# A change to a kernel

A Trainium2 kernel in raw Bass for eight cores. Each change is traced through the code before it is run; then its result is given, and at the end why.

## The inputs

From the reference program:

~~~python
kernel_name = 'mk_prb_d1_jaxref_1024_9348d3'
~~~

The reference program's inputs, by name, type and shape, before any split over the cores:

~~~text
L0_attn_h_t: float32 [8, 2048, 1024]
L0_attn_W_DQ: float32 [1024, 32]
L0_attn_b_DQ: float32 [32]
L0_attn_W_UQ: float32 [32, 1024]
L0_attn_b_UQ: float32 [1024]
L0_attn_W_DKV: float32 [1024, 32]
L0_attn_b_DKV: float32 [32]
L0_attn_W_UK: float32 [32, 1024]
L0_attn_b_UK: float32 [1024]
L0_attn_W_UV: float32 [32, 1024]
L0_attn_b_UV: float32 [1024]
L0_attn_W_QR: float32 [32, 256]
L0_attn_b_QR: float32 [256]
L0_attn_W_KR: float32 [1024, 32]
L0_attn_b_KR: float32 [32]
L0_attn_W_O: float32 [1024, 1024]
L0_attn_b_O: float32 [1024]
L0_ffn_router_w: float32 [8, 1024]
L0_ffn_router_b: float32 [8]
L0_ffn_temperature: float32 [1]
L0_ffn_wg: float32 [8, 1024, 2048]
L0_ffn_wp: float32 [8, 1024, 2048]
L0_ffn_wo: float32 [8, 2048, 1024]
~~~

## The kernel

This version passes the check below. Parts that the changes do not touch are left out, as marked.

~~~python
import math
import contextlib
import numpy as np
import ml_dtypes
import concourse.bass as bass
import concourse.mybir as mybir
F32 = mybir.dt.float32
BF16 = mybir.dt.bfloat16
F16 = mybir.dt.float16
I32 = mybir.dt.int32
AF = mybir.ActivationFunctionType
ALU = mybir.AluOpType
AX = mybir.AxisListType
D = 1024
# ... lines 15 to 18 left out
E = 8
FF = 2048
EPS = 1e-5
SC = 1.0 / math.sqrt(DK + DHR)
CAP = 544
# ... lines 24 to 36 stand in the diff
             + ["t_pre", "t_tr", "t_pj", "t_tm", "t_q", "t_s", "t_pv", "t_uz", "t_gt", "t_wp",
# ... lines 38 to 44 stand in the diff
GPOS = {"A1": 0, "A2": 1, "P1": 2, "P2": 3, "A3": 4, "P3": 5, "A4": 6}
GLEN = 7
A5POS = 3 * GLEN
RKPOS = A5POS + 10
LSPOS = RKPOS + 6
def gate_steps(n):
    out = []
    if n < 3 * GLEN:
        for nm, o in GPOS.items():
            if n % GLEN == o:
                out.append((nm, n // GLEN))
    if n == A5POS:
        out.append(("A5", 0))
    if n == RKPOS:
        out.append(("RK", 0))
    if n == LSPOS:
        out.append(("LS", 0))
# ... lines 62 to 64 left out
    nv = len([x for x in V_TILES if x <= i])
    return nv, i + 1 - nv
UNIT_OF = {_e: _e + 1 for _e in range(7)}
# ... lines 68 to 73 stand in the diff
    if e not in UNIT_OF:
        return []
    return list(range(K1 if e == 0 else 0, 16))
def next_unit(e):
    return UNIT_OF.get(e + 1)
def projected(e, ft):
    if e % 2 == 0 or ft not in YFT:
        return []
    i = 4 * (e // 2) + 2 * YFT.index(ft)
    return [i, i + 1]
def plan():
    where, before, last, order = {}, {}, {}, [0, 1, 2, 3]
    def use(u, allowed):
        k = [x for x in order if x in allowed][0]
        order.remove(k)
        order.append(k)
# ... lines 90 to 108 left out
        for ft in range(16):
# ... lines 110 to 127 left out
def freed(use):
# ... lines 129 to 143 left out
    if k == "LS":
        return "v_ls", 3
# ... lines 146 to 151 left out
    if k == "G":
        return "s_relu", 16 * i + use[2] + 1
    if k == "P":
        return "v_h", 16 * i + use[2] + 1
    if JORD[use[2]] == 4:
        return "v_er", 2 * i + 1
    return "v_ea", 5 * i + use[2] + 1
def build_nc(T):
    NT = T // 128
    NB = T // 512
    WHERE, BEFORE = plan()
    nc = bass.Bass("TRN2", target_bir_lowering=False)
    dx = nc.dram_tensor("x", [T, D], F32, kind="ExternalInput").ap()
    dy = nc.dram_tensor("y", [T, D], F32, kind="ExternalOutput").ap()
    dw = {}
    for nm, shp in [("wo_attn", [H * DK, D]), ("wg", [E, D, FF]), ("wp", [E, D, FF]), ("wexp", [E, FF, D]),
# ... lines 168 to 177 stand in the diff
        for nm, shp, dt in [
            ("cb", [128, 512], BF16), ("cf", [128, KW], F32), ("tok", [128, NT, 1], F32), ("io", [128, 5], F16), ("rb16", [128, 2 * NT], F16),
            ("wcat", [128, 8, 104], BF16),
            ("rbB", [128, 8], F32), ("tmpB", [128, 4], F32), ("epsc", [128, 1], F32),
            ("P96", [128, T], BF16), ("kk2", [128, T], BF16), ("ckt", [128, NT, 32], BF16),
            ("Gt", [128, 8, 64], BF16), ("gcst", [128, 8], BF16), ("wpr", [128, 2, D], BF16), ("c0", [1, D], BF16),
            ("qt", [128, 2, 2, 512], BF16), ("Eb", [128, 4, 1024], BF16),
            ("ucp", [128, 512], F32), ("zcp", [128, 512], F32), ("rz", [128, 512], F32),
# ... lines 186 to 193 stand in the diff
            ("rl", [128, 2, CAP], BF16),
        ]:
            S[nm] = en(nc.sbuf_tensor("s_" + nm, shp, dt)).ap()
        pb = en(nc.psum_tensor("psum8", [128, 4096], F32)).ap()
        pbf = pb.bitcast(BF16)
        m = {s: en(nc.semaphore("sem_" + s)) for s in SEM_NAMES}
# ... lines 200 to 202 left out
        for q, nm in enumerate(("eyeb", "onesb", "ltri")):
            S[nm] = S["cb"][:, q * 128:(q + 1) * 128]
        iob = S["cb"][:, 384:512]
        S["eyef"], S["onesf"] = S["cf"][:, KI:KI + 128], S["cf"][:, KO:KO + 128]
        S["ec"] = S["cf"][:, KE:KE + 24].rearrange("p (k e) -> p k e", k=3)
        S["bcat"] = S["cf"][0:96, KB:KB + 1]
# ... lines 209 to 217 stand in the diff
        xbk = [S["xT"][:, :, 0:512], S["Eb"].rearrange("p a b -> p (a b)")[:, 0:4096].rearrange(
            "p (c t) -> p c t", c=8)]
        pre = S["yg"].rearrange("p a b -> p (a b)").bitcast(BF16)
# ... lines 221 to 224 left out
        lav = S["la"].rearrange("p (i e) -> p i e", e=8)
        gexv = S["gex"].rearrange("p (i e) -> p i e", e=8)
# ... lines 227 to 230 left out
        oh1 = S["oh"][:, 0, :].rearrange("p (i e) -> p i e", e=8)
        oh2 = S["oh"][:, 1, :].rearrange("p (i e) -> p i e", e=8)
        obh = S["yg"].rearrange("p a b -> p (a b)").bitcast(F16)[:, 0:4096].rearrange("p (b j) -> p b j", j=32)
# ... lines 234 to 237 left out
        rT = S["yg"].rearrange("p a b -> p (a b)")[0:8, 2560:3072]
        gk = S["gk"].rearrange("p (i e) -> p i e", e=8)
        rgx = ring[:, 0, :].bitcast(F32).rearrange("p (s d) -> p s d", s=2)
        rxn = ring[:, 1, 0:D]
# ... lines 242 to 244 left out
        rzr = ring[:, 1, D:2 * D]
        rrl = ring[:, 1, 3 * D:3 * D + 512]
        rqs, rcs = ring[:, 9, 0:128], ring[:, 9, 128:256]
        rE, rET = ring[:, 10, 0:T], ring[:, 10, T:2 * T].rearrange("p (k q) -> p k q", k=NT)
# ... lines 249 to 258 left out
        def _(q):
# ... lines 260 to 263 left out
            q.dma_start(out=S["cb"], in_=dw["pb"]).then_inc(m["qc"], 16)
            q.dma_start(out=S["cf"], in_=dw["pk"][:, 0:KW]).then_inc(m["qc2"], 16)
            q.dma_start(out=wst, in_=dw["pk"][:, KW:KF].rearrange("p (k w) -> p k w", k=3)).then_inc(m["qc2"], 16)
            for i in range(2, XSLOTS):
                load_x(i)
# ... lines 269 to 280 stand in the diff
                    i = 4 * b + k
                    q.dma_start(out=yg[k], in_=dy[i * 128:(i + 1) * 128, :]).then_inc(m["al%d" % k], 16)
                for k in range(4):
                    i = 4 * b + k
                    q.wait_ge(m["v_y"], i + 1)
                    q.dma_start(out=dy[i * 128:(i + 1) * 128, :], in_=yg[k]).then_inc(m["as"], 16)
            q.wait_ge(m["yi"], 16 * NT)
            q.wait_ge(m["as"], 16 * NT)
            q.wait_ge(m["sc"], 80 * E)
            q.wait_ge(m["v_fl"], 1)
            bad = q.value_load(S["fl"][0:1, 1:2])
            with q.If(bad > 0):
                q.wait_ge(m["r_sl"], 8)
                q.dma_start(out=dxs2.rearrange("(j p) d -> p j d", p=128),
                            in_=rzr.unsqueeze(1).broadcast_to([128, E * REG // 128, D])).then_inc(m["r_z"], 16)
# ... lines 296 to 300 left out
                for b in range(E * 4):
# ... lines 302 to 305 left out
                    for j in range(4):
                        n = 4 * b + j
                        q.wait_ge(m["r_so"], n + 1)
                        q.dma_start(out=dor2[n * 128:(n + 1) * 128, :], in_=S["yg"][:, 0, :]).then_inc(m["r_st"], 16)
                for i in range(NT):
# ... lines 311 to 314 left out
                    q.dma_start(out=dy[i * 128:(i + 1) * 128, :], in_=rgx[:, 0, :]).then_inc(m["r_y"], 16)
                q.wait_ge(m["r_y"], 16 * NT)
        @block.gpsimd
        def _(g):
            g.memset(warm, 0.0).then_inc(m["p_wm"], 1)
            g.dma_start(out=pre[0:33, 0:4096], in_=dw["pw"]).then_inc(m["qk"], 16)
            g.dma_start(out=S["c0"], in_=dw["bo"].rearrange("(o d) -> o d", o=1)).then_inc(m["qk"], 16)
            g.dma_start(out=S["Gt"][64:97, :, 32:64], in_=dw["pq"].rearrange("p (h c) -> p h c", h=8)).then_inc(m["qk"], 16)
            def load_w(e, i):
                w = NW * e + i
                dst = ring[:, w % NW, :]
                if i < 8:
                    hf, gp, ch = i // 4, (i % 4) // 2, i % 2
                    if e >= 1:
                        g.wait_ge(m["t_p" if gp else "t_g"], 16 * (e - 1) + 8 * hf + 8)
                    src = dw["wp" if gp else "wg"][e, :, hf * 1024:(hf + 1) * 1024]
                    g.dma_start(out=dst.rearrange("p (c f) -> p c f", c=4),
                                in_=src.rearrange("(p c) f -> p c f", c=8)[:, 4 * ch:4 * ch + 4, :]).then_inc(m["w%d" % i], 16)
                else:
                    k = i - 8
                    if e >= 1:
                        if k < 3:
                            g.wait_ge(m["t_wf"], 3 * (e - 1) + k + 1)
                        else:
                            g.wait_ge(m["t_o"], 5 * e)
# ... lines 340 to 370 stand in the diff
                        g.wait_ge(m["yg%d" % j], 16 * (e + 1))
                g.wait_ge(m["v_ea"], 5 * e + q + 1)
                j = JORD[q]
                r = 128 if j < 4 else 32
                off = bass.IndirectOffsetOnAxis(ap=S["lsts"][0:r, 5 * e + j:5 * e + j + 1], axis=0)
                g.indirect_dma_start(out=dy, out_offset=off, in_=yg[j][0:r, :], in_offset=None,
                                     bounds_check=T - 1, oob_is_err=False).then_inc(m["sc"], 16)
            for i in range(NT):
                g.wait_ge(m["s_xn"], i + 1)
                g.tensor_scalar(xin[:, i % XSLOTS, :], xin[:, i % XSLOTS, :], S["rsd"][:, i, 1:2], S["nmr"][:, i:i + 1],
                                ALU.mult, ALU.add).then_inc(m["p_r"], 1)
                if i == 0:
                    g.wait_ge(m["qc"], 16)
                    g.tensor_copy(iobj, iob.unsqueeze(2).broadcast_to([128, 128, 32])).then_inc(m["p_mv"], 1)
                if i == 12:
                    g.wait_ge(m["x3"], 32)
                    load_w(0, 0)
                    load_w(0, 1)
            g.wait_ge(m["w0"], 16)
            load_w(0, 2)
            g.wait_ge(m["w1"], 16)
            load_w(0, 3)
            g.wait_ge(m["w2"], 16)
            g.wait_ge(m["yi"], 16 * NT)
            load_w(0, 4)
            load_w(0, 5)
            g.wait_ge(m["t_pj"], NB)
            g.wait_ge(m["v_tk"], 1)
            g.wait_ge(m["v_t"], 18)
            g.tensor_tensor(oev.rearrange("p (k i) e -> p k i e", k=2),
                            S["oh"].rearrange("p k (i e) -> p k i e", e=8),
                            S["tok"].unsqueeze(1).broadcast_to([128, 2, NT, 8]), ALU.mult).then_inc(m["p_mv"], 1)
            g.wait_ge(m["p_mv"], 2)
            g.wait_ge(m["v_g"], 40)
            g.tensor_tensor(obv[:, 0:NT, :].rearrange("p j (e a) -> p j e a", a=5),
# ... lines 406 to 431 stand in the diff
                if e + 1 < E:
                    for i in range(8, NW):
                        load_w(e + 1, i)
            g.wait_ge(m["v_fl"], 1)
            bad = g.value_load(S["fl"][0:1, 1:2])
            with g.If(bad > 0):
                g.wait_ge(m["r_z"], 16)
                for i in range(NT):
                    g.wait_ge(m["r_xn"], i + 1)
                    for k in range(2):
                        g.indirect_dma_start(out=dxs2, out_offset=bass.IndirectOffsetOnAxis(ap=rsl[:, k, i:i + 1], axis=0),
                                             in_=rxn, in_offset=None).then_inc(m["r_sc"], 16)
                for b in range(E * 4):
# ... lines 445 to 458 left out
                g.wait_ge(m["r_st"], 16 * E * 16)
                for i in range(NT):
                    if i >= 1:
                        g.wait_ge(m["r_vy"], i)
                    for k in range(2):
                        g.indirect_dma_start(out=rgg[:, k, :], out_offset=None, in_=dor2,
                                             in_offset=bass.IndirectOffsetOnAxis(ap=rsl[:, k, i:i + 1], axis=0)
                                             ).then_inc(m["r_g"], 16)
                    g.wait_ge(m["r_x"], 16 * (NT + i + 1))
                    g.tensor_scalar(rgx[:, 0, :], rgx[:, 0, :], S["rsd"][:, i, 1:2], S["nmr"][:, i:i + 1],
                                    ALU.mult, ALU.add).then_inc(m["r_pr"], 1)
        @block.tensor
        def _(t):
# ... lines 472 to 474 left out
            def prep_transposes():
                t.wait_ge(m["qk"], 3 * 16)
# ... lines 477 to 495 left out
            def project(B):
# ... lines 497 to 503 left out
                else:
                    t.wait_ge(m["s_pj"], 2 * B)
# ... lines 506 to 510 left out
            def token_major(B):
                t.wait_ge(m["v_rt"], B + 1)
                t.wait_ge(m["s_pj"], 2 * B + 1)
# ... lines 514 to 525 left out
            t.wait_ge(m["qc"], 16)
            for i in range(NT):
                t.wait_ge(m["s_xn"], i + 1)
# ... lines 529 to 567 left out
            def q_proj(u):
                k = take(("Q", u))
                qb, gg = u // 2, u % 2
                if u == 0:
                    t.wait_ge(m["s_pj"], 2 * NB)
# ... lines 573 to 587 left out
            def values(u, kt):
                n = 16 * u + kt
                t.wait_ge(m["s_ex"], 2 * n + 2)
# ... lines 591 to 610 left out
            def out_weights(i):
                k = take(("W", i))
                t.wait_ge(m["qwo"], 16)
# ... lines 614 to 623 left out
                mm.then_inc(m["t_wp"], 1)
            def gating(n2):
                for nm, it in gate_steps(n2):
# ... lines 627 to 643 left out
                    if nm == "RK":
                        k = take((nm, it))
                        t.wait_ge(m["v_t"], 25)
# ... lines 647 to 685 left out
            def up(e, ft, i, nm, sem):
                k = take((nm, e, ft))
                for c in range(8):
# ... lines 689 to 691 left out
                    wt = ring[:, wi, :].rearrange("p (c f) -> p c f", c=4)
# ... lines 693 to 696 left out
            def down(e, q):
                k = take(("O", e, q))
                j = JORD[q]
                for f in range(16):
# ... lines 701 to 704 left out
                    wt = ring[:, 8 + f // 4, :].rearrange("p (f d) -> p f d", f=4)
# ... lines 706 to 712 left out
            def down_rest(e, q):
                k = take(("O", e, q))
                for f4 in range(4):
                    wt = ring[:, 8 + f4, :].rearrange("p (f d) -> p f d", f=4)
# ... lines 717 to 761 left out
            with t.If(bad > 0):
                for b in range(E * 4):
# ... lines 764 to 771 left out
                    for ft in range(16):
# ... lines 773 to 777 left out
                        for i, sem in ((0, "r_tg"), (1, "r_tp")):
                            wt = rwc[:, i, :].rearrange("p (c f) -> p c f", c=8)
# ... lines 780 to 785 left out
                    for j in range(4):
# ... lines 787 to 789 left out
                        for f in range(16):
                            wt = rwc[:, 2 + f // 4, :].rearrange("p (f d) -> p f d", f=4)
# ... lines 792 to 795 left out
                for i in range(NT):
                    for h in range(H):
# ... lines 798 to 800 left out
                        if n == 0:
                            t.wait_ge(m["r_so"], 16 * E)
# ... lines 803 to 834 left out
        def _(v):
            v.memset(S["epsc"], EPS).then_inc(m["v_pre"], 1)
            v.memset(S["P96"][96:97, :], 1.0).then_inc(m["v_pre"], 1)
            def joint_weights():
                v.wait_ge(m["qc2"], 2 * 16)
# ... lines 840 to 858 left out
            def temperature():
                v.tensor_scalar_max(tp[:, 1:2], S["cf"][:, KT:KT + 1], 0.1).then_inc(m["v_t"], 1)
                v.wait_ge(m["v_t"], 1)
                v.reciprocal(tp[:, 2:3], tp[:, 1:2]).then_inc(m["v_t"], 1)
                v.wait_ge(m["v_t"], 2)
                v.tensor_scalar(S["rbB"], S["cf"][:, KR:KR + 8], tp[:, 2:3], None, ALU.mult).then_inc(m["v_t"], 1)
# ... lines 865 to 874 left out
            def norm(i):
                v.wait_ge(m["s_sd"], i + 1)
# ... lines 877 to 879 left out
                v.scalar_tensor_tensor(S["nmr"][:, i:i + 1], S["mv"][:, i, 0:1], -1.0, S["rsd"][:, i, 0:1],
                                       ALU.mult, ALU.mult).then_inc(m["v_nm"], 1)
# ... lines 882 to 901 left out
            for i in range(NT + 6):
# ... lines 903 to 908 left out
                if i == 3:
                    temperature()
                    v.wait_ge(m["v_t"], 3)
# ... lines 912 to 922 left out
            def d1(it):
                v.wait_ge(m["v_g"], 10 * it)
                v.reduce_max(gs[:, :, 0:1], lav, axis=AX.X).then_inc(m["v_g"], 1)
                v.wait_ge(m["v_g"], 10 * it + 1)
                v.tensor_tensor(lav, lav, gs[:, :, 0:1].broadcast_to([128, NT, 8]), ALU.subtract).then_inc(m["v_g"], 1)
            def top2():
                n = [3]
                def after(k=None):
                    v.wait_ge(m["v_t"], n[0] if k is None else k)
                def done(ins):
                    ins.then_inc(m["v_t"], 1)
# ... lines 934 to 937 left out
                v.wait_ge(m["s_g"], 13)
# ... lines 939 to 961 left out
                done(v.tensor_tensor(S["selb"].rearrange("p (i e) -> p i e", e=8), oh1, oh2, ALU.add))
# ... lines 963 to 975 left out
            def ranks_of(k):
                o = k * 1024
                v.wait_ge(m["t_gt"], 10)
                rk = pb[:, o:o + 128].rearrange("p (i e) -> p i e", e=8)
                v.tensor_tensor(gexv, oh1, rk, ALU.mult).then_inc(m["v_g"], 1)
                v.tensor_tensor(lav, oh2, rk, ALU.mult).then_inc(m["v_g"], 1)
                v.tensor_copy(S["rk"], pb[:, o:o + 128]).then_inc(m["v_t"], 1)
                v.reduce_max(gs[0:1, 0, 7:8], pb[0:1, o + 512:o + 520], axis=AX.X).then_inc(m["v_t"], 1)
                r, a = S["rab"][:, 0], S["rab"][:, 1]
                v.wait_ge(m["v_g"], 32)
                v.reduce_sum(r[:, 0, :].unsqueeze(2), gexv, axis=AX.X).then_inc(m["v_g"], 1)
                v.reduce_sum(r[:, 1, :].unsqueeze(2), lav, axis=AX.X).then_inc(m["v_g"], 1)
                v.wait_ge(m["v_t"], 27)
                v.tensor_copy(S["fl"][0:1, 0:1], gs[0:1, 0, 7:8]).then_inc(m["v_t"], 1)
                v.wait_ge(m["v_g"], 34)
                v.tensor_scalar(a, r, 128.0, None, ALU.is_ge).then_inc(m["v_g"], 1)
                for q in range(3):
                    v.wait_ge(m["v_g"], 35 + q)
                    v.scalar_tensor_tensor(a, r, 128.0 * (q + 2), a, ALU.is_ge, ALU.add).then_inc(m["v_g"], 1)
                v.wait_ge(m["v_g"], 38)
                rb = S["rb16"]
                v.scalar_tensor_tensor(rb.rearrange("p (k i) -> p k i", k=2), a, -128.0, r, ALU.mult, ALU.add
                                       ).then_inc(m["v_g"], 1)
                v.wait_ge(m["v_tk"], 2)
                v.tensor_tensor(oa, S["io"].unsqueeze(1).broadcast_to([128, 2 * NT, 5]),
                                a.rearrange("p k i -> p (k i)").unsqueeze(2).broadcast_to([128, 2 * NT, 5]), ALU.is_equal
# ... lines 1002 to 1004 left out
                v.tensor_tensor(obh, iobj, rb.unsqueeze(1).broadcast_to([128, 128, 2 * NT]), ALU.is_equal
                                ).then_inc(m["v_ob"], 1)
                v.wait_ge(m["v_g"], 40)
                v.tensor_tensor(obv[:, NT:2 * NT, :].rearrange("p j (e a) -> p j e a", a=5),
                                oev[:, NT:2 * NT, :].unsqueeze(3).broadcast_to([128, NT, 8, 5]),
                                oa[:, NT:2 * NT, :].unsqueeze(2).broadcast_to([128, NT, 8, 5]), ALU.mult
                                ).then_inc(m["v_ob"], 1)
            def lists_of(k):
                o = k * 1024
                v.wait_ge(m["t_gt"], 11)
                v.tensor_scalar(S["lst"], pb[:, o:o + 40], -1.0, 0.0, ALU.add, ALU.max).then_inc(m["v_ls"], 1)
            def scatter_lists(k):
                o = k * 1024
                v.tensor_scalar(S["lz"], pb[:, o:o + 40], 0.0, float(2 * T), ALU.is_equal, ALU.mult).then_inc(m["v_ls"], 1)
# ... lines 1019 to 1029 stand in the diff
            def copy_unit(u):
                v.wait_ge(m["t_pv"], 16 * (u + 1))
                v.wait_ge(m["v_un"], u)
                v.wait_ge(m["v_rz"], 2 * u)
                v.tensor_copy(S["ucp"], bank(6)).then_inc(m["v_uz"], 1)
                v.tensor_copy(S["zcp"], bank(7)).then_inc(m["v_uz"], 1)
            def finish_unit(u):
# ... lines 1037 to 1039 left out
                else:
                    v.wait_ge(m["s_uz"], 2)
                v.reciprocal(S["rz"], S["zcp"]).then_inc(m["v_rz"], 1)
                v.wait_ge(m["v_rz"], 2 * u + 1)
                v.tensor_tensor(S["un"][:, gg, qb * 512:(qb + 1) * 512], S["ucp"], S["rz"], ALU.mult
                                ).then_inc(m["v_un"], 1)
                v.reduce_max(S["zst"][:, u:u + 1], S["zcp"], axis=AX.X)
                v.tensor_reduce(S["zst"][:, 8 + u:9 + u], S["zcp"], axis=AX.X, op=ALU.min).then_inc(m["v_rz"], 1)
            def add_expert(e, q):
# ... lines 1049 to 1061 stand in the diff
                    v.scalar_tensor_tensor(yt, rs[0:32, :], w, yt, ALU.mult, ALU.add).then_inc(m["v_er"], 1)
                    v.wait_ge(m["v_er"], 2 * e + 2)
                    v.scalar_tensor_tensor(yt, rs[32:64, :], w, yt, ALU.mult, ALU.add).then_inc(m["v_ea"], 1)
            def add_projection(i):
                v.wait_ge(m["al%d" % (i % 4)], 16 * (i // 4 + 1))
                v.wait_ge(m["t_y"], i + 1)
                v.tensor_tensor(yg[i % 4], yg[i % 4], slot(WHERE[("Y", i)]), ALU.add).then_inc(m["v_y"], 1)
            def gating(n2):
                for nm, it in gate_steps(n2):
                    if nm == "A1":
                        v.wait_ge(m["s_g"], 4 * it + 1)
                        v.reduce_sum(gs[:, :, 1:2], gexv, axis=AX.X).then_inc(m["v_g"], 1)
                    if nm == "A2":
                        v.wait_ge(m["s_g"], 4 * it + 2)
                        v.tensor_tensor(lav, lav, gs[:, :, 2:3].broadcast_to([128, NT, 8]), ALU.subtract
                                        ).then_inc(m["v_g"], 1)
                        v.wait_ge(m["v_g"], 10 * it + 4)
                        v.reduce_max(cs[:, 0, :], laT, axis=AX.X).then_inc(m["v_g"], 1)
                    if nm == "P1":
                        o = WHERE[(nm, it)] * 1024
                        v.wait_ge(m["t_gt"], 3 * it + 1)
                        v.reduce_max(gs[0:8, 0, 3:4], pb[0:8, o:o + 128], axis=AX.X).then_inc(m["v_g"], 1)
                        v.wait_ge(m["v_g"], 10 * it + 6)
                        v.tensor_scalar(cs[0:8, 1, :], S["eyef"][0:8, 0:8], gs[0:8, 0, 3:4], None, ALU.mult
                                        ).then_inc(m["v_g"], 1)
                    if nm == "P2":
                        o = WHERE[(nm, it)] * 1024
                        v.wait_ge(m["t_gt"], 3 * it + 2)
                        v.tensor_tensor(lav, lav, pb[:, o:o + 8].unsqueeze(1).broadcast_to([128, NT, 8]),
                                        ALU.subtract).then_inc(m["v_g"], 1)
                    if nm == "A3":
                        v.wait_ge(m["s_g"], 4 * it + 3)
                        v.reduce_sum(cs[:, 2, :], gexT, axis=AX.X).then_inc(m["v_g"], 1)
                    if nm == "A4":
                        v.wait_ge(m["s_g"], 4 * it + 4)
                        v.tensor_tensor(lav, lav, cs[:, 3, :].unsqueeze(1).broadcast_to([128, NT, 8]),
                                        ALU.subtract).then_inc(m["v_g"], 1)
                        if it < 2:
# ... lines 1100 to 1105 stand in the diff
                        lists_of(WHERE[(nm, it)])
            def weights(i):
                k = WHERE[("W", i)]
                v.wait_ge(m["t_wp"], i + 1)
                if i < 2:
                    v.tensor_copy(S["wpr"][:, i, :], slot(k)).then_inc(m["v_pre"], 1)
                else:
                    v.wait_ge(m["qk"], 3 * 16)
                    for dh in range(2):
                        v.tensor_tensor(S["c0"][:, dh * 512:(dh + 1) * 512], bank(2 * k + dh)[0:1, :],
                                        S["c0"][:, dh * 512:(dh + 1) * 512], ALU.add).then_inc(m["v_pre"], 1)
# ... lines 1117 to 1132 left out
            def range_sums():
                v.reduce_max(cs[:, 0, 0:1], S["zst"][:, 0:8], axis=AX.X).then_inc(m["v_zf"], 1)
                v.tensor_reduce(cs[:, 0, 1:2], S["zst"][:, 8:16], axis=AX.X, op=ALU.min).then_inc(m["v_zf"], 1)
# ... lines 1136 to 1139 left out
                v.tensor_tensor(cs[:, 0, 3:4], cs[:, 0, 0:1], cs[:, 0, 2:3], ALU.add).then_inc(m["v_zf"], 1)
            def set_flag():
                v.tensor_scalar(gs[0:1, 0, 6:7], gs[0:1, 0, 7:8], float(CAP), None, ALU.is_gt).then_inc(m["v_fl2"], 1)
                v.wait_ge(m["t_zf"], 1)
                v.wait_ge(m["v_fl2"], 2)
# ... lines 1145 to 1153 stand in the diff
                    n = 16 * e + ft
                    v.wait_ge(m["s_relu"], n + 1)
                    v.wait_ge(m["t_p"], n + 1)
                    v.tensor_tensor(hT[:, ft, :].rearrange("p (a b) -> p a b", a=2),
                                    S["rl"][:, n % 2, :].rearrange("p (a b) -> p a b", a=2),
                                    slot(k).rearrange("p (a b) -> p a b", a=2)[:, :, 0:HC], ALU.mult
                                    ).then_inc(m["v_h"], 1)
                    if e == 0 and ft in WFT:
                        weights(WFT.index(ft))
                    for i in projected(e, ft):
                        add_projection(i)
                    if e + 1 == E and ft == 10:
                        range_sums()
                for q in range(5):
                    add_expert(e, q)
                    if q == 2 and next_unit(e) is not None:
                        evac_q(next_unit(e), WHERE[("Q", next_unit(e))])
# ... lines 1171 to 1176 stand in the diff
                        copy_unit(UNIT_OF[e])
                    if q == 2 and e in UNIT_OF:
                        finish_unit(UNIT_OF[e])
            v.wait_ge(m["v_fl"], 1)
            bad = v.value_load(S["fl"][0:1, 1:2])
            with v.If(bad > 0):
                v.wait_ge(m["sc"], 80 * E)
                v.memset(rzr, 0.0).then_inc(m["r_sl"], 1)
                v.memset(rrl, 1.0).then_inc(m["r_sl"], 1)
                v.tensor_tensor(gk, S["rk"].rearrange("p (i e) -> p i e", e=8),
                                S["ec"][:, 2:3, :].broadcast_to([128, NT, 8]), ALU.add).then_inc(m["r_sl"], 1)
                v.wait_ge(m["r_sl"], 3)
                v.tensor_tensor(gexv, oh1, gk, ALU.mult).then_inc(m["r_sl"], 1)
                v.tensor_tensor(lav, oh2, gk, ALU.mult).then_inc(m["r_sl"], 1)
                v.wait_ge(m["r_sl"], 5)
                v.reduce_sum(gs[:, :, 0:1], gexv, axis=AX.X).then_inc(m["r_sl"], 1)
                v.reduce_sum(gs[:, :, 1:2], lav, axis=AX.X).then_inc(m["r_sl"], 1)
                v.wait_ge(m["r_sl"], 7)
                v.tensor_copy(rsl.rearrange("p k i -> p i k"), gs[:, :, 0:2]).then_inc(m["r_sl"], 1)
                for b in range(E * 4):
# ... lines 1197 to 1200 left out
                    for ft in range(16):
# ... lines 1202 to 1204 left out
                        v.tensor_tensor(hT[:, ft, 0:512], S["rl"][:, 0, 0:512], bank(1), ALU.mult).then_inc(m["r_vh"], 1)
                for i in range(NT):
                    for h in range(H):
# ... lines 1208 to 1212 left out
                        v.reduce_max(rst[:, 0:1], pb[:, 0:T], axis=AX.X).then_inc(m["r_vz"], 1)
                        v.wait_ge(m["r_vz"], 2 * n + 1)
                        v.tensor_scalar(rst[:, 1:2], rst[:, 0:1], -SC, None, ALU.mult).then_inc(m["r_vm"], 1)
# ... lines 1216 to 1237 left out
                    v.tensor_tensor(xt, xt, pb[:, 4 * 512:6 * 512], ALU.add).then_inc(m["r_vy"], 1)
        @block.scalar
        def _(s):
            def sqrt(i):
# ... lines 1242 to 1244 left out
                s.activation(out=S["rsd"][:, i, 1:2], in_=S["mv"][:, i, 1:2], func=AF.Sqrt, bias=S["epsc"]
                             ).then_inc(m["s_sd"], 1)
            def evac_pj(B):
                if B == 0:
                    s.wait_ge(m["qc2"], 2 * 16)
                s.wait_ge(m["t_pj"], B + 1)
                s.activation(out=S["P96"][0:96, B * 512:(B + 1) * 512], in_=pb[0:96, 2 * 512:3 * 512],
                             func=AF.Identity, bias=S["bcat"]).then_inc(m["s_pj"], 1)
                s.activation(out=S["kk2"][64:128, B * 512:(B + 1) * 512], in_=pb[0:64, 2 * 512:3 * 512],
                             func=AF.Identity, bias=S["bcat"][0:64, :]).then_inc(m["s_pj"], 1)
# ... lines 1255 to 1263 left out
            for i in range(NT + 4):
                if i + 1 < NT:
                    sqrt(i + 1)
                if i < NT:
                    s.wait_ge(m["v_nm"], 2 * i + 2)
                    s.activation(out=xn[:, i, :], in_=xin[:, i % XSLOTS, :], func=AF.Identity, bias=S["nmr"][:, i:i + 1],
                                 scale=S["rsd"][:, i, 0:1]).then_inc(m["s_xn"], 1)
# ... lines 1271 to 1276 left out
            def exp(n2):
# ... lines 1278 to 1280 left out
                s.activation(out=S["Eb"][:, n2 % 4, :], in_=slot(WHERE[("S", n2)]), func=AF.Exp, scale=SC
                             ).then_inc(m["s_ex"], 1)
            def gating(n2):
                for nm, it in gate_steps(n2):
                    if nm == "A1":
                        s.wait_ge(m["v_g"], 10 * it + 2)
                        s.activation(out=S["gex"], in_=S["la"], func=AF.Exp).then_inc(m["s_g"], 1)
                    if nm == "A2":
                        s.wait_ge(m["v_g"], 10 * it + 3)
                        s.activation(out=gs[:, :, 2:3].squeeze(2), in_=gs[:, :, 1:2].squeeze(2), func=AF.Ln
                                     ).then_inc(m["s_g"], 1)
                    if nm == "A3":
                        s.wait_ge(m["v_g"], 10 * it + 8)
                        s.activation(out=S["gex"], in_=S["la"], func=AF.Exp).then_inc(m["s_g"], 1)
                    if nm == "A4":
                        o = WHERE[("P3", it)] * 1024
                        s.wait_ge(m["t_gt"], 3 * it + 3)
                        s.activation(out=cs[:, 3, :], in_=pb[:, o:o + 8], func=AF.Ln).then_inc(m["s_g"], 1)
                    if nm == "A5":
                        s.wait_ge(m["v_g"], 30)
                        s.activation(out=S["gex"], in_=S["la"], func=AF.Exp).then_inc(m["s_g"], 1)
            for n2 in range(32 + 2 * K1):
                exp(n2)
                gating(n2)
                if n2 == 33:
                    s.wait_ge(m["t_pv"], 16)
                    s.activation(out=S["ucp"], in_=bank(6), func=AF.Copy).then_inc(m["s_uz"], 1)
                    s.activation(out=S["zcp"], in_=bank(7), func=AF.Copy).then_inc(m["s_uz"], 1)
            for e in range(E):
                u = UNIT_OF.get(e)
                kts = key_tiles(e)
                for ft in range(16):
                    k = WHERE[("G", e, ft)]
                    n = 16 * e + ft
                    s.wait_ge(m["t_g"], n + 1)
                    if n >= 2:
                        s.wait_ge(m["v_h"], n - 1)
                    s.activation(out=S["rl"][:, n % 2, :].rearrange("p (a b) -> p a b", a=2),
                                 in_=slot(k).rearrange("p (a b) -> p a b", a=2)[:, :, 0:HC], func=AF.Relu
                                 ).then_inc(m["s_relu"], 1)
                    if ft < len(kts):
                        exp(32 * u + 2 * kts[ft])
                        exp(32 * u + 2 * kts[ft] + 1)
                q = JORD.index(4)
# ... lines 1325 to 1330 stand in the diff
            with s.If(bad > 0):
                s.wait_ge(m["r_sl"], 8)
                for i in range(NT):
# ... lines 1334 to 1338 left out
                for b in range(E * 4):
# ... lines 1340 to 1345 left out
                    for j in range(4):
# ... lines 1347 to 1350 left out
                        s.activation(out=S["yg"][:, 0, :], in_=pb[:, 2 * 512:4 * 512], func=AF.Copy).then_inc(m["r_so"], 1)
                for n in range(NT * H):
                    s.wait_ge(m["r_vm"], n + 1)
                    s.activation(out=rE, in_=pb[:, 0:T], func=AF.Exp, bias=rst[:, 1:2], scale=SC,
# ... lines 1355 to 1390 left out
def kernel(**inputs):
    from concourse.bass_utils import run_bass_kernel_spmd
    x = np.asarray(inputs["L0_attn_h_t"], np.float32)
    B, T, _ = x.shape
# ... lines 1395 to 1398 left out
~~~

## The check

Each version is built for the chip and then run in the instruction-level simulator with its race detector on. The run must end, and the outputs must be finite and agree with the reference within bounds. A version can fail by a data race, a semaphore race, a deadlock, NaN or inf, wrong values, a read of memory that it has not written, or a refusal by the build. The simulator fills memory that was never written with NaN and refuses most reads of bytes that still belong to an earlier tile.

## Change 1, to the kernel above

~~~diff
--- before.py
+++ after.py
@@ -24,13 +24,13 @@
 HC = CAP // 2
 REG = 2048
 ZMAX = 1e25
-ROWS = E * CAP
+RW = D + 2 * E
 NW = 12
 KB, KR, KT, KE, KV, KP, KI, KO, KW = 0, 1, 9, 10, 34, 50, 51, 179, 307
 KF = KW + 768
 BF = ml_dtypes.bfloat16
 XSLOTS = 12
-SEM_NAMES = (["qc", "qk", "qwo", "qc2", "xw", "xs", "yi", "wt", "wl", "sc", "as"]
+SEM_NAMES = (["qc", "qk", "qwo", "qc2", "xw", "xs", "yi", "wt", "sc", "as"]
              + ["x%d" % i for i in range(XSLOTS)]
              + ["al%d" % i for i in range(4)] + ["yg%d" % i for i in range(5)]
              + ["w%d" % i for i in range(NW)]
@@ -38,7 +38,7 @@
                 "t_x", "t_g", "t_p", "t_o", "t_wf", "t_y",
                 "v_pre", "v_st", "v_nm", "v_tr", "v_tm", "v_q", "v_uz", "v_rz", "v_un", "v_g", "v_t",
                 "v_h", "v_x", "v_ea", "v_y", "v_wt",  "v_zf", "v_wc", "v_rt", "v_ob", "v_ls", "p_mv", "p_wm", "v_tk", "s_tr", "v_fl", "v_fl2", "t_zf",
-                "s_sd", "s_xn", "s_pj", "s_ex", "s_g", "s_relu", "s_uz", "v_er", "s_rs", "p_r"]
+                "s_sd", "s_xn", "s_pj", "s_ex", "s_g", "s_relu", "s_uz", "v_er", "v_wl", "s_rs", "p_r"]
              + ["r_z", "r_x", "r_xn", "r_sc", "r_sl", "r_xs", "r_w", "r_wo", "r_tx", "r_vx", "r_tg", "r_tp", "r_sr", "r_vh",
                 "r_to", "r_so", "r_st", "r_tq", "r_vq", "r_ts", "r_vm", "r_se", "r_te", "r_ve", "r_tu", "r_vz",
                 "r_vu", "r_tn", "r_vn", "r_ty", "r_g", "r_pr", "r_vc", "r_vy", "r_y"])
@@ -68,6 +68,7 @@
 K1 = 8
 JORD = (0, 4, 1, 2, 3)
 XAT = ((0, 1), (), (2, 3), (4,), ())
+GFT = ((1, 2, 3, 4, 5), (10, 11, 12, 13, 14))
 WFT = (7, 8, 9)
 YFT = (5, 6)
 def key_tiles(e):
@@ -168,10 +169,9 @@
                     ("pw", [33, 4 * D]), ("pq", [33, H * DHR]), ("bo", [D]), ("pk", [128, KF])]:
         dw[nm] = nc.dram_tensor(nm, shp, F32, kind="ExternalInput").ap()
     dw["pb"] = nc.dram_tensor("pb", [128, 512], BF16, kind="ExternalInput").ap()
-    dxn = nc.dram_tensor("xn_rows", [T, D], BF16, kind="Internal").ap()
+    dxn = nc.dram_tensor("xn_rows", [T, RW // 2], I32, kind="Internal").ap()
     dxs2 = nc.dram_tensor("xs_all", [E * REG, D], BF16, kind="Internal").ap()
     dor2 = nc.dram_tensor("out_all", [E * REG, D], F32, kind="Internal").ap()
-    dwt = nc.dram_tensor("w_rows", [T, E], F32, kind="Internal").ap()
     with contextlib.ExitStack() as stack:
         en = stack.enter_context
         S = {}
@@ -186,8 +186,8 @@
             ("un", [128, 2, T], BF16), ("zst", [128, 16], F32),
             ("bst", [128, 4, 12], F32), ("mv", [128, NT, 2], F32), ("rsd", [128, NT, 2], F32), ("nmr", [128, NT], F32),
             ("la", [128, 128], F32), ("gex", [128, 128], F32), ("gs", [128, 16, 8], F32), ("cs", [128, 4, 8], F32),
-            ("oh", [128, 2, 128], F32), ("gk", [128, 128], F32), ("selb", [128, 128], BF16), ("rk", [128, 128], F32),
-            ("lst", [128, 40], I32), ("lsts", [128, 40], I32), ("lz", [128, 40], F32), ("wl", [128, 2, 5, E], F32),
+            ("oh", [128, 2, 128], F32), ("gk", [128, 128], F32), ("wr", [128, 128], F32), ("selb", [128, 128], BF16), ("rk", [128, 128], F32),
+            ("lst", [128, 40], I32), ("lsts", [128, 40], I32), ("lz", [128, 40], F32), ("wl", [128, 2, 5], F32),
             ("rab", [128, 2, 2, NT], F32), ("w12", [128, 2, NT], F32), ("cnt", [128, 8], BF16), ("fl", [1, 4], I32),
             ("xT", [128, 8, CAP], BF16), ("yg", [128, 4, D], F32),
             ("moe", [128, 16 * D], BF16), ("ring", [128, NW, 4096], BF16),
@@ -209,9 +209,10 @@
         wst = S["un"][:, 1, :].bitcast(F32)[:, 0:768].rearrange("p (k w) -> p k w", k=3)
         xn = S["moe"].rearrange("p (i d) -> p i d", i=NT)
         hT = S["moe"][:, 0:16 * CAP].rearrange("p (f t) -> p f t", f=16)
-        xsb = S["moe"][:, 16 * CAP:16 * CAP + 5 * D].rearrange("p (j d) -> p j d", j=5)
+        xsb = S["moe"][:, 16 * CAP:16 * CAP + 5 * RW].rearrange("p (j d) -> p j d", j=5)
+        xsw = S["moe"][:, 16 * CAP:16 * CAP + 5 * RW].bitcast(F32).rearrange("p (j d) -> p j d", j=5)[:, :, D // 2:]
         yg = [S["yg"][:, j, :] for j in range(4)]
-        yg.append(S["moe"][:, 16 * CAP + 5 * D:16 * CAP + 7 * D].bitcast(F32))
+        yg.append(S["moe"][:, 16 * CAP + 5 * RW:16 * CAP + 5 * RW + 2 * D].bitcast(F32))
         rs = S["moe"][0:64, 16 * CAP:16 * CAP + 2 * D].bitcast(F32)
         WO = ring[:, 8:10, :].rearrange("p a (c d) -> p (a c) d", d=D)
         xin = ring[:, 4:10, :].rearrange("p a b -> p (a b)").bitcast(F32).rearrange("p (s d) -> p s d", s=XSLOTS)
@@ -269,12 +270,13 @@
             for i in range(NT):
                 q.wait_ge(m["p_r"], i + 1)
                 q.dma_start(out=dy[i * 128:(i + 1) * 128, :], in_=xin[:, i % XSLOTS, :]).then_inc(m["yi"], 16)
-                q.dma_start(out=dxn[i * 128:(i + 1) * 128, :], in_=xn[:, i, :]).then_inc(m["xw"], 16)
+                q.dma_start(out=dxn[i * 128:(i + 1) * 128, 0:D // 2], in_=xn[:, i, :].bitcast(I32)).then_inc(m["xw"], 16)
                 if i + XSLOTS < NT:
                     q.wait_ge(m["yi"], 16 * (i + 1))
                     load_x(i + XSLOTS)
             q.wait_ge(m["v_wt"], 3)
-            q.dma_start(out=dwt.rearrange("(i p) e -> p i e", p=128), in_=gexv).then_inc(m["wt"], 16)
+            q.dma_start(out=dxn.rearrange("(i p) w -> p i w", p=128)[:, :, D // 2:],
+                        in_=S["wr"].bitcast(I32).rearrange("p (i w) -> p i w", i=NT)).then_inc(m["wt"], 16)
             for b in range(NB):
                 q.wait_ge(m["sc"], 80 * (2 * b + 1))
                 for k in range(4):
@@ -340,31 +342,25 @@
                     src = dw["wexp"][e, k * 512:(k + 1) * 512, :]
                     g.dma_start(out=dst.rearrange("p (f d) -> p f d", f=4),
                                 in_=src.rearrange("(f p) d -> p f d", p=128)).then_inc(m["w%d" % i], 16)
-            def gather_x(e):
-                if e >= 1:
+            def gather_x(e, j):
+                if j == 0 and e >= 1:
                     g.wait_ge(m["t_x"], 5 * e)
-                if e >= 2:
+                if j == 0 and e >= 2:
                     g.wait_ge(m["v_ea"], 5 * (e - 2) + 2)
-                for j in range(5):
-                    r = 128 if j < 4 else 32
-                    g.indirect_dma_start(out=xsb[0:r, j, :], out_offset=None, in_=dxn,
-                                         in_offset=bass.IndirectOffsetOnAxis(ap=S["lst"][0:r, 5 * e + j:5 * e + j + 1], axis=0)
-                                         ).then_inc(m["xs"], 16)
-            def gather_y(e):
-                if e >= 1:
+                r = 128 if j < 4 else 32
+                off = bass.IndirectOffsetOnAxis(ap=S["lst"][0:r, 5 * e + j:5 * e + j + 1], axis=0)
+                g.indirect_dma_start(out=xsb[0:r, j, :].bitcast(I32), out_offset=None, in_=dxn, in_offset=off
+                                     ).then_inc(m["xs"], 16)
+            def gather_y(e, q):
+                if q == 0 and e >= 1:
                     g.wait_ge(m["sc"], 80 * e)
-                if e % 2 == 1:
+                if q == 0 and e % 2 == 1:
                     g.wait_ge(m["as"], 64 * (e // 2 + 1))
-                for j in JORD:
-                    r = 128 if j < 4 else 32
-                    off = bass.IndirectOffsetOnAxis(ap=S["lst"][0:r, 5 * e + j:5 * e + j + 1], axis=0)
-                    g.indirect_dma_start(out=S["wl"][0:r, e % 2, j, :], out_offset=None, in_=dwt, in_offset=off
-                                         ).then_inc(m["wl"], 16)
-                for j in JORD:
-                    r = 128 if j < 4 else 32
-                    off = bass.IndirectOffsetOnAxis(ap=S["lst"][0:r, 5 * e + j:5 * e + j + 1], axis=0)
-                    g.indirect_dma_start(out=yg[j][0:r, :], out_offset=None, in_=dy, in_offset=off
-                                         ).then_inc(m["yg%d" % j], 16)
+                j = JORD[q]
+                r = 128 if j < 4 else 32
+                off = bass.IndirectOffsetOnAxis(ap=S["lst"][0:r, 5 * e + j:5 * e + j + 1], axis=0)
+                g.indirect_dma_start(out=yg[j][0:r, :], out_offset=None, in_=dy, in_offset=off
+                                     ).then_inc(m["yg%d" % j], 16)
             def scatter_y(e, q):
                 if q == 0:
                     for j in range(5):
@@ -406,26 +402,34 @@
                             oev[:, 0:NT, :].unsqueeze(3).broadcast_to([128, NT, 8, 5]),
                             oa[:, 0:NT, :].unsqueeze(2).broadcast_to([128, NT, 8, 5]), ALU.mult).then_inc(m["p_mv"], 1)
             g.wait_ge(m["xw"], NT * 16)
+            g.wait_ge(m["wt"], 16)
             g.wait_ge(m["v_ls"], 1)
-            gather_x(0)
+            for j in range(5):
+                gather_x(0, j)
             g.dma_start(out=WO, in_=dw["wo_attn"].rearrange("(c p) d -> p c d", p=128)).then_inc(m["qwo"], 16)
             load_w(0, 6)
             load_w(0, 7)
             load_w(0, 10)
             load_w(0, 11)
-            g.wait_ge(m["t_wp"], 3)
-            load_w(0, 8)
-            load_w(0, 9)
-            g.wait_ge(m["wt"], 16)
-            g.wait_ge(m["v_ls"], 3)
-            gather_y(0)
             for e in range(E):
+                xft, yft = (GFT[1], GFT[0]) if e in (2, 4, 6) else GFT
+                for ft in range(16):
+                    if ft == 8 and e + 1 < E:
+                        for i in range(4):
+                            load_w(e + 1, i)
+                    if e == 0 and ft == 9:
+                        g.wait_ge(m["t_wp"], 3)
+                        load_w(0, 8)
+                        load_w(0, 9)
+                        g.wait_ge(m["v_ls"], 3)
+                    if ft in xft and e + 1 < E:
+                        g.wait_ge(m["t_g"], 16 * e + ft)
+                        gather_x(e + 1, xft.index(ft))
+                    if ft in yft:
+                        g.wait_ge(m["t_g"], 16 * e + ft)
+                        gather_y(e, yft.index(ft))
                 if e + 1 < E:
-                    gather_x(e + 1)
-                if e >= 1:
-                    gather_y(e)
-                if e + 1 < E:
-                    for i in range(8):
+                    for i in range(4, 8):
                         load_w(e + 1, i)
                 for q in range(5):
                     scatter_y(e, q)
@@ -1019,11 +1023,13 @@
                 v.wait_ge(m["v_ls"], 2)
                 v.scalar_tensor_tensor(S["lsts"], pb[:, o:o + 40], -1.0, S["lz"], ALU.add, ALU.add).then_inc(m["v_ls"], 1)
             def weight_rows():
-                for k, (oh, dst) in enumerate(((oh1, gexv), (oh2, lav))):
+                wr = S["wr"].rearrange("p (i e) -> p i e", e=8)
+                v.wait_ge(m["v_t"], 25)
+                for k, (oh, dst) in enumerate(((oh1, wr), (oh2, gk))):
                     v.tensor_tensor(dst, oh, S["w12"][:, k, :].unsqueeze(2).broadcast_to([128, NT, 8]), ALU.mult
                                     ).then_inc(m["v_wt"], 1)
                 v.wait_ge(m["v_wt"], 2)
-                v.tensor_tensor(gexv, gexv, lav, ALU.add).then_inc(m["v_wt"], 1)
+                v.tensor_tensor(wr, wr, gk, ALU.add).then_inc(m["v_wt"], 1)
             def evac_q(u, k):
                 v.wait_ge(m["t_q"], u + 1)
                 v.tensor_copy(S["qt"][:, u % 2, :, :].rearrange("p a b -> p (a b)"), slot(k)).then_inc(m["v_q"], 1)
@@ -1049,13 +1055,13 @@
                 j = JORD[q]
                 ps = slot(WHERE[("O", e, q)])
                 v.wait_ge(m["t_o"], 5 * e + q + 1)
-                v.wait_ge(m["wl"], 80 * (e + 1))
+                v.wait_ge(m["v_wl"], 2 * e + 2)
                 v.wait_ge(m["yg%d" % j], 16 * (e + 1))
                 if j < 4:
-                    v.scalar_tensor_tensor(yg[j], ps, S["wl"][:, e % 2, j, e:e + 1], yg[j], ALU.mult, ALU.add
+                    v.scalar_tensor_tensor(yg[j], ps, S["wl"][:, e % 2, j:j + 1], yg[j], ALU.mult, ALU.add
                                            ).then_inc(m["v_ea"], 1)
                 else:
-                    w, yt = S["wl"][0:32, e % 2, j, e:e + 1], yg[j][0:32, :]
+                    w, yt = S["wl"][0:32, e % 2, j:j + 1], yg[j][0:32, :]
                     v.wait_ge(m["s_rs"], e + 1)
                     v.tensor_tensor(rs, rs, ps[0:64, :], ALU.add).then_inc(m["v_er"], 1)
                     v.wait_ge(m["v_er"], 2 * e + 1)
@@ -1100,6 +1106,7 @@
                             d1(it + 1)
                     if nm == "A5":
                         top2()
+                        weight_rows()
                     if nm == "RK":
                         ranks_of(WHERE[(nm, it)])
                     if nm == "LS":
@@ -1145,9 +1152,12 @@
                 v.tensor_tensor(gs[0:1, 0, 5:6], gs[0:1, 0, 6:7], bank(6)[0:1, 0:1], ALU.add).then_inc(m["v_fl2"], 1)
                 v.wait_ge(m["v_fl2"], 3)
                 v.tensor_scalar(S["fl"][0:1, 1:2], gs[0:1, 0, 5:6], 1.0, None, ALU.min).then_inc(m["v_fl"], 1)
+            def slot_weights(e):
+                v.tensor_copy(S["wl"][:, e % 2, 0:4].unsqueeze(2), xsw[:, 0:4, e:e + 1]).then_inc(m["v_wl"], 1)
+                v.tensor_copy(S["wl"][0:32, e % 2, 4:5], xsw[0:32, 4, e:e + 1]).then_inc(m["v_wl"], 1)
             for j in range(5):
                 evac_rows(0, j)
-            weight_rows()
+            slot_weights(0)
             for e in range(E):
                 for ft in range(16):
                     k = WHERE[("P", e, ft)]
@@ -1171,6 +1181,8 @@
                     if e + 1 < E:
                         for j in XAT[q]:
                             evac_rows(e + 1, j)
+                            if j == 0:
+                                slot_weights(e + 1)
                     elif q == 0:
                         set_flag()
                     if q == 0 and e in UNIT_OF:
@@ -1325,6 +1337,7 @@
                 s.wait_ge(m["t_o"], 5 * e + q + 1)
                 if e + 1 < E:
                     s.wait_ge(m["t_x"], 5 * (e + 1) + 2)
+                    s.wait_ge(m["v_wl"], 2 * (e + 2))
                 s.activation(out=rs, in_=slot(WHERE[("O", e, q)])[64:128, :], func=AF.Copy).then_inc(m["s_rs"], 1)
             s.wait_ge(m["v_fl"], 1)
             bad = s.value_load(S["fl"][0:1, 1:2])
~~~

### Trace

1. Hunks, roughly in diff order.
- `ROWS` goes. `RW = D + 2 * E` = 1040 arrives. Semaphore `wl` goes and `v_wl` comes. `GFT` is added.
- `dxn` becomes [T, 520] I32 and `dwt` goes.
- SBUF `wr` [128,128] F32 is added and `wl` shrinks to [128,2,5].
- `xsb` gets a stride of 1040, `xsw` is an F32 view of its tails, and `yg[4]` moves up.
- Sync writes xn rows into columns 0:512 of `dxn` and weights into 512:520.
- `gather_x(e, j)` and `gather_y(e, q)` issue one DMA per call. The Pool loop interleaves them by `t_g`.
- `weight_rows` moves to A5 and uses `wr` and `gk`. `slot_weights` copies from `xsw` to `wl`.
- `add_expert` waits on `v_wl`. The scalar engine waits on `v_wl` before writing `rs`.

2. Addresses in `moe` (16384 BF16 elements). `16*CAP` = 8704. `xsb` covers 8704 to 13904, and `yg[4]` covers 13904 to 15952, inside the tensor. The F32 view has row length 520, so `[:, :, D // 2:]` is 8 wide, matching E. Byte offset 17408 is 4-byte aligned. The copy `[128,4,1]` from `xsw[:, 0:4, e:e+1]` matches in shape.

3. Space. The printed tensors, with T = 2048 and `wr` included, add to about 211458 bytes per partition. The skill page on SBUF gives about 208 KiB usable. Growth is 512 − 280 = 232 bytes. The remaining bytes, about 1,400, hold small roundings, so no refusal is visible.

4. DRAM rows. Sync writes `dxn[..., 0:D // 2]` from a bitcast of 1024 BF16, which is 512 I32. The weight DMA writes 16 × 8 I32 words per partition to 512:520 after `v_wt` 3. Pool waits `xw` 256 and `wt` 16 before `gather_x(0, 0)`. Every gathered byte is therefore written. The source and destination rows are both 520 I32, so there is no cast.

5. Do the moved weights read finished inputs? `weight_rows` follows `top2()` and waits `v_t` 25. The tensor engine waits for 25 at RK, and `ranks_of` adds two before waiting for 27, so 25 is the count after `top2`. `wr` is written by the first multiply, `gk` by the second, and the sum waits `v_wt` 2. `ranks_of` still writes its own `gexv` and `lav`, so removing the old uses costs nothing. The fallback rewrites `gk` before reading it.

6. Pool order for a cycle. At e=0, `xft` = 1..5 and `yft` = 10..14. Ft 1..5 wait `t_g` 1..5. Ft 8 loads ring 0..3 of expert 1 after `t_g`/`t_p` 8. Ft 9 waits `t_wp` 3, from the output weights at `WFT` 7, 8, 9, before loads 8 and 9, which only the down matmuls need. At e=1, ft 10 waits `sc` 80 and `as` 64; the latter needs `v_y` 4 from projections at ft 5 and 6. At e=2, `yft` is 1..5 and `xft` 10..14. At e=7 there are no x gathers, and y gathers run at 10..14. No cycle appears in these lines.

7. `v_wl` counts. `slot_weights(0)` gives 2, and `add_expert(0, ·)` waits for 2. In q=0 of expert e, `slot_weights(e + 1)` brings it to 2e+4. The scalar wait `2 * (e + 2)` is that number. For e=6 it is 16. For e=7 it is skipped. Before `slot_weights(e + 1)` rewrites a parity slot of `wl`, `add_expert(e, 0)` has waited on `yg`, whose gather Pool issues only after `scatter_y(e - 1, 4)` has waited for `v_ea` 5e.

8. `rs` covers `xsb` elements 0 to 2048 on partitions 0..63: all of row slot 0 with its weights, and 1008 elements of slot 1. The scalar write waits `t_x` 5(e+1)+2 and `v_wl` 2(e+2), so both the transposes and the copies are finished. That overlap is closed.

9. Does `slot_weights` see landed data for all five slots? It follows `evac_rows(e + 1, 0)`, whose wait and the tensor wait on `xs` are left out. The five gathers share `xs`, and the DMA page says only a full count proves landing. The hidden wait cannot be judged from here.

10. Who protects `xsw` from the next gather? For e ≥ 2, `gather_x(e, 0)` waits `v_ea` 5(e−2)+2. For e=2 that is 2, raised in q=1 of expert 0. Vector issues `slot_weights(1)` in q=0 of expert 0, earlier on its FIFO queue. The middle trip e=4 waits for 12, after `slot_weights(3)` in q=0 of expert 2. Those are covered.

11. The e=1 trip has no `v_ea` wait. Pool executes `g.wait_ge(m["t_g"], 16 * e + ft)` with value 1, then `g.wait_ge(m["t_x"], 5 * e)` with value 5, then writes `xsb[0:128, 0, :]`, including elements 1024..1039. Vector runs `evac_rows(0, 0..4)` and only then `slot_weights(0)`, which reads exactly those elements for slot 0. `t_x` 5 proves the transposes finished, not the Vector copies. `t_g` 1 can need at most the evacuated `xT`, made before `slot_weights(0)`. The first Vector result after it that the printed loop feeds back is `v_h` 1, which needs `t_p` 1 and is not a prerequisite of the first gate product as printed.

12. Could another Pool wait close it? Before that gather come `v_ls` 1, the WO load and loads 6, 7, 10, 11, and none waits on `v_wl`. `v_ls` 3 comes only at ft 9. The scalar wait on `v_wl` is in the down phase. Slot reuse in `take(("G", 0, 0))` refers to earlier users, and `freed` names no `v_wl` in its printed part. The new read thus has no printed release to the next writer. In time the copies usually finish first, but nothing printed orders them.

13. Y gathers: slot 4 of `yg` no longer overlaps `xsb`, and `sc` 80e covers the previous scatters. `as` covers odd experts against sync's use of the four shared tiles. These places hold.

14. Weighing: the layout, counts and values hold. The remaining fault is the unordered write by `gather_x(1, 0)` against the Vector reads in `slot_weights(0)`, a write-after-read hazard on `moe`. An unseen dependency in the left-out tensor lines could still order it. The forecast is a data race report at expert 0, around the first gate tile.

Verdict before the run: it fails with a data race (chance of passing: 36 in 100).

### Result

The version failed with a data race.

~~~text
RaceCondition: Single-core race (core 0)
WRITE(s_moe) without proper synchronization with prior op READ(s_moe) which is DVE instruction #220, but this WRITE is only synchronized with DVE instructions through #219. The current op is SDMA packets on SWDGE queue 0 (qPoolDynamic) engines 0,1,2,3,4,5,6,7,8,9,10,11,12,13,14,15 (#19 on engine 0).
Prior Instruction I-31628 : DVE TensorCopy out=[dt.float32@s_wl_set:[[10, 128], [1, 4]]] in=[dt.float32@s_moe_set+4864:[[8192, 128], [520, 4]]]  update:S[sem_v_wl]++1
Current Instruction I-676 :  PL DMACopy out=[dt.int32@s_moe_set+4352:[[8192, 128], [1, 520]]] in=[dt.int32@xn_rows_set:[[520, 2048], [1, 520]], dt.int32@s_lst_set+5:[[40, 128], [1, 1]], R[Pool_last_index]] queue=qPoolDynamic mode=Copy oob_is_err=True cce_op=AluOpType.bypass single_packet=False ant_dge_precooked=False  update:S[sem_xs]+=16
~~~

## Trying a fix

Step 11 found it. `s_lst_set+5` identifies the writer as `gather_x(1, 0)`. The write starts at int32 4352 and the read, DVE #220 in `slot_weights(0)`, at float32 4864: row words 512 to 519. `t_x` covers no Vector copy, so Pool needs `v_wl` at 2e.

~~~diff
--- before.py
+++ after.py
@@ -346,4 +346,5 @@
                 if j == 0 and e >= 1:
                     g.wait_ge(m["t_x"], 5 * e)
+                    g.wait_ge(m["v_wl"], 2 * e)
                 if j == 0 and e >= 2:
                     g.wait_ge(m["v_ea"], 5 * (e - 2) + 2)
~~~

Both copies of `slot_weights(e - 1)` are counted by 2e, and the four later gathers follow the wait in Pool order. At e=1 the copies need only the gathers of expert 0, already issued; from e=2 on the `v_ea` waits of `scatter_y` already imply the count, so no cycle arises. All increments come from Vector, so no semaphore race follows. The remaining risk is a second fault in the reordered gathers or in left-out waits on `xs`. Chance of passing: 85 in 100.

The patched version passed the check.

The pass confirms that ordering `gather_x(1, 0)` after both weight copies removes the reported race; it was not run on a chip. This cures the fault and keeps the change. At e = 1 that gather, and whatever follows it in Pool order, now waits for the two copies; later trips were already ordered. That the copies need no later Pool work rests on `evac_rows`, whose waits are left out; the run of the patched version ended, so no cycle arose. Two corrections: "row words 512 to 519" describes the whole tail, while the reported read takes word 512 of each row; "`t_x` covers no Vector copy" is too broad: the message grants the write order through #219 and does not name the wait that gives it. What counts is that `t_x` does not cover the two weight copies.

## Why change 1 failed

The rule is that a DMA that overwrites a buffer must be ordered, directly or through a chain of waits, after every read of the bytes that it replaces. It comes from the message and from the page "Trainium Architecture — The Big Picture" of the Trainium skill, which calls unsynced concurrent access to the same memory a real hazard. Before the change the weights went from `dwt` into `wl` by their own gathers, so Vector read no tail in `xsb`, and `t_x` was enough at e = 1. On a chip a late copy could take another token's weights; not run.

The trace in hindsight. The forecast was right, by the right cause. Step 11 decided it, and step 12 rightly found no other printed Pool wait.

Two steps are false in a detail that does not touch the forecast. Step 11 says that `slot_weights(0)` reads "exactly those elements", 1024..1039, for slot 0; `e:e + 1` at e = 0 takes one float32 of the eight, elements 1024 and 1025. Step 13 says that slot 4 of `yg` "no longer overlaps" `xsb`; it did not overlap before either, since it began at `16 * CAP + 5 * D`, where the old `xsb` ended.

The result settles the doubt in steps 11, 12 and 14: no left-out tensor line orders the copy before the gather. Step 9 rested on left-out `xs` waits; the patched version's pass gives no simulator objection there. Step 12's "usually finish first" is a guess that no run tested.

To carry over. When a change gives a buffer a new reader, as here by packing extra data into a gathered row, check that the next write into that buffer is ordered after that reader too, directly or through other waits, above all on the first reuse, where later trips' waits are skipped.
